# A change to a kernel

A Trainium2 kernel in raw Bass. Each change is traced through the code before it is run; then its result is given, and at the end why.

## The inputs

From the reference program:

~~~python
kernel_name = 'mk_conv_seq_d2_conv_nhwc512_r2_66afb5'
~~~

The reference program's inputs, by name, type and shape:

~~~text
x: float32 [2, 32, 32, 256]
L0_conv_gamma: float32 [256]
L0_conv_beta: float32 [256]
L0_conv_wq: float32 [256, 256]
L0_conv_bq: float32 [256]
L0_conv_wk: float32 [256, 256]
L0_conv_bk: float32 [256]
L0_conv_wv: float32 [256, 256]
L0_conv_bv: float32 [256]
L0_conv_wp: float32 [256, 256]
L0_conv_bp: float32 [256]
L1_conv_gn_gamma: float32 [256]
L1_conv_gn_beta: float32 [256]
L1_conv_wq: float32 [256, 256]
L1_conv_bq: float32 [256]
L1_conv_wk: float32 [256, 256]
L1_conv_bk: float32 [256]
L1_conv_wv: float32 [256, 256]
L1_conv_bv: float32 [256]
L1_conv_wo: float32 [256, 256]
L1_conv_bo: float32 [256]
~~~

## The kernel

This version passes the check below. Parts that the changes do not touch are left out, as marked.

~~~python
from contextlib import ExitStack
import concourse.bass as bass
from concourse import mybir
F32 = mybir.dt.float32
F32R = mybir.dt.float32r
ALU = mybir.AluOpType
ACT = mybir.ActivationFunctionType
AX_X = mybir.AxisListType.X
P = 128
GROUPS = 32
EPS = (1e-5, 1e-6)
BANK = 512
VECTORS = ("gamma", "beta", "bv", "bq", "bk", "bp")
WIDE = VECTORS[3:]
def two_attention_layers(nc, x, layers, vectors, out):
    IMAGES, N, C = x.shape
    LAYERS = len(layers)
    UNITS = IMAGES * LAYERS
    KC = C // P
    NB = N // P
    HALVES = N // BANK
    CHUNKS = UNITS * HALVES
    QB = BANK // P
    PER_GROUP = C // GROUPS
    WX = C + 2
    VX = 2 * C + 2
    SCALE = C ** -0.5
    NV = len(VECTORS)
    NR = NB // 2
    TQ = KC * HALVES
    RING = 4
    TILES = 12
    assert C == 256 and N == 1024 and IMAGES == 2 and LAYERS == 2
    x_rows = x.rearrange("b (p k) c -> b p k c", k=NB)
    vectors_of_layer = vectors.rearrange("(a l v) c -> a l v c", a=1, v=NV)
    out_rows = out.rearrange("b (p k) c -> b p k c", k=NB)
    def tile_of(c, kb):
        return (c * NB + kb) % TILES
    ring_order = [("t", 0, h, k) for h in range(HALVES) for k in range(KC)]
# ... lines 40 to 53 left out
    with ExitStack() as ctx:
        def sb(name, shape, dt=F32, stack=ctx):
            return stack.enter_context(nc.sbuf_tensor(name, shape, dt))
        def ps(name):
            return ctx.enter_context(nc.psum_tensor(name, [P, BANK], F32))
        def sem(name):
            return ctx.enter_context(nc.semaphore(name))
# ... lines 61 to 64 left out
        vec_cols = sb("vec_cols", [P, KC, LAYERS * NV])
# ... lines 66 to 69 left out
        U0, D0, NATT = 0, KC, KC + 1
        att = sb("att", [P, LAYERS, NATT])
        eps = sb("eps", [P, LAYERS])
        out_bias = sb("out_bias", [P, LAYERS, C])
        xraw = sb("xraw", [P, KC, N])
# ... lines 75 to 78 left out
        V = [sb(f"V{i}", [P, NB, VX], F32R) for i in range(2)]
        w_row = sb("w_row", [P, NB])
        R = sb("R", [P, BANK])
# ... lines 82 to 84 left out
        S = sb("S", [P, TILES, BANK])
        row_inv = sb("row_inv", [P, 2])
        bn = sb("bn", [P, KC, NR, 6])
# ... lines 88 to 97 left out
        gain = sb("gain", [P, KC])
        gain_mean = sb("gain_mean", [P, KC])
        shift = sb("shift", [P, KC])
        with ExitStack() as early:
            w_raw = {(l, k): sb(f"w_{k}{l}", [P, KC, C], stack=early)
                     for l in range(LAYERS) for k in ("wq", "wk", "wv", "wp")}
            vec_rows = sb("vec_rows", [LAYERS * NV, C], stack=early)
            wide = sb("wide", [P, LAYERS, len(WIDE), C], stack=early)
            wqT = sb("wqT", [P, LAYERS, KC, C], stack=early)
            wkT_bk = sb("wkT_bk", [P, LAYERS, KC, C + 1], stack=early)
            wvT = sb("wvT", [P, LAYERS, KC, C], stack=early)
            products = sb("products", [P, LAYERS, NATT, C], stack=early)
        P_hi = sb("P_hi", [P, TILES, BANK], F32R)
        P_lo = sb("P_lo", [P, TILES, BANK], F32R)
        ring = [ps(f"ring{i}") for i in range(RING)]
        O = [ps(f"O{i}") for i in range(2)]
        X = ps("X")
        Z = ps("Z")
        def bank_of(*tile):
            return ring[ring_place[tile] % RING]
        def output_bank(c, j):
            return bank_of("O", c, j) if ("O", c, j) in ring_place else O[j % 2]
        ld_x = [[sem(f"ld_x{b}_{r}") for r in range(NR)] for b in range(IMAGES)]
        ld_w = {(l, k): sem(f"ld_{k}{l}") for l in range(LAYERS) for k in ("wq", "wk", "wv", "wp")}
        ld_vec = sem("ld_vec")
        ld_wide = [sem(f"ld_wide{l}") for l in range(LAYERS)]
        stored = sem("stored")
        po_const = sem("po_const")
        po_bk = sem("po_bk")
# ... lines 127 to 134 left out
        pe_xT = sem("pe_xT")
# ... lines 136 to 144 left out
        ac_A = sem("ac_A")
        ac_Wx = sem("ac_Wx")
        ac_xT = sem("ac_xT")
        ac_xh = sem("ac_xh")
        ac_t = sem("ac_t")
        ac_V = sem("ac_V")
        ac_S = sem("ac_S")
# ... lines 152 to 155 left out
        dv_A = sem("dv_A")
        dv_Wx = sem("dv_Wx")
        dv_ob = sem("dv_ob")
        dv_att = sem("dv_att")
        dv_bn = sem("dv_bn")
        dv_stat = sem("dv_stat")
        dv_xn = sem("dv_xn")
# ... lines 163 to 171 left out
        AGGR, DEV, DEV2, VARC, VARE, R0SQ, RERR, RSTD, GAIN, GMUL, SHIFT = range(1, 12)
        STAT = SHIFT
        def count_R(c, kb):
            return c * (NB - 1) + kb
        block = ctx.enter_context(nc.Block())
        @block.sync
        def _(sp):
            def load_image(b):
                for r in range(NR):
                    sp.dma_start(xnat[:, b, 2 * r:2 * r + 2, :], x_rows[b, :, 2 * r:2 * r + 2, :]
                                 ).then_inc(ld_x[b][r], 16)
            def load_weights(l, names):
                for name in names:
                    sp.dma_start(w_raw[l, name][:], layers[l][name].rearrange("(k p) d -> p k d", p=P)
                                 ).then_inc(ld_w[l, name], 16)
            def load_wide(l):
                at = VECTORS.index(WIDE[0])
                sp.dma_start(wide[:, l], vectors_of_layer[:, l, at:at + len(WIDE), :].to_broadcast([P, len(WIDE), C])
                             ).then_inc(ld_wide[l], 16)
            load_image(0)
            load_weights(0, ("wq", "wk"))
            load_wide(0)
            load_weights(0, ("wv", "wp"))
            load_weights(1, ("wq", "wk", "wv", "wp"))
            load_wide(1)
            load_image(1)
            for u in range(UNITS - IMAGES, UNITS):
                for i in range(NB):
                    sp.wait_ge(dv_O, u * NB + i + 1)
                    sp.dma_start(out_rows[u % IMAGES, :, i, :], xnat[:, u % IMAGES, i, :]).then_inc(stored, 16)
            sp.wait_ge(stored, 16 * IMAGES * NB)
        @block.gpsimd
        def _(pool):
# ... lines 205 to 217 left out
            def power(v):
                pool.wait_ge(dv_stat, v * STAT + VARE)
                nc.gpsimd.tensor_tensor(r0[:], var_e[:], minus_half[:], ALU.pow).then_inc(po_r0, 1)
            def residual(u, i):
                pool.wait_ge(pe_xT, u * NR + i // 2 + 1)
                rows = xnat[:, u % IMAGES, i, :]
                nc.gpsimd.tensor_tensor(rows, rows, out_bias[:, u // IMAGES, :], ALU.add).then_inc(po_resid, 1)
            def p_low(c, kb):
                pool.wait_ge(ac_P, c * NB + kb + 1)
                tile = tile_of(c, kb)
                nc.gpsimd.tensor_tensor(P_lo[:, tile, :], S[:, tile, :], P_hi[:, tile, :].bitcast(F32), ALU.subtract
                                        ).then_inc(po_P, 1)
# ... lines 230 to 232 left out
                nc.gpsimd.tensor_copy(wkT_bk[:, l, :, C], vec_cols[:, :, l * NV + VECTORS.index("bk")]
                                      ).then_inc(po_bk, 1)
            power(0)
            pool.wait_ge(dv_ob, 1)
            for u in range(UNITS):
                for i in range(NB):
# ... lines 239 to 248 left out
        def _(act):
            act.dma_start(vec_rows[:], vectors).then_inc(ld_vec, 16)
            def raw_rows(v, r, bank):
                act.wait_ge(pe_xT, v * NR + r + 1)
                if v:
                    act.wait_ge(dv_xl, v * TQ)
                nc.scalar.copy(xraw[:, :, 2 * r * P:2 * (r + 1) * P], bank[:, :].rearrange("p (k n) -> p k n", k=KC)
                               ).then_inc(ac_xT, 1)
            def weight_transposed(l, n):
                bank, dst = ((O[0], wqT[:, l]), (O[1], wkT_bk[:, l, :, 0:C]), (X, wvT[:, l]))[n]
                act.wait_ge(pe_wT, 3 * l + n + 1)
                nc.scalar.copy(dst, bank[:, :].rearrange("p (k c) -> p k c", k=KC)).then_inc(ac_wT, 1)
            def A_high(l, k):
                bank = (ring if l == 0 else O)[k]
                act.wait_ge(pe_A, KC * l + k + 1)
                nc.scalar.activation(A_hi[:, l, k, :], bank[:, 0:C], ACT.Identity, scale=SCALE)
                nc.scalar.activation(Wx_hi[:, l, k, C:C + 1], bank[:, C:C + 1], ACT.Identity, scale=SCALE
                                     ).then_inc(ac_A, 1)
            def Wx_high(l, k):
                bank = ring[2 + k][:, 0:C] if l == 0 else X[:, k * C:(k + 1) * C]
                act.wait_ge(pe_Wx, KC * l + (k + 1 if l == 0 else KC))
                nc.scalar.copy(Wx_hi[:, l, k, 0:C], bank).then_inc(ac_Wx, 1)
            def xn_high(v, q):
                h, k = divmod(q, KC)
                if v:
                    act.wait_ge(pe_S, v * 2 * NB)
                act.wait_ge(dv_xn, v * TQ + q + 1)
                cols = slice(h * BANK, (h + 1) * BANK)
                nc.scalar.copy(xn_hi[:, k, cols], xraw[:, k, cols]).then_inc(ac_xh, 1)
            for r in range(NR):
                raw_rows(0, r, ring[r])
# ... lines 280 to 291 left out
            xn_high(0, 3)
            def t_high(u, h, k):
                act.wait_ge(pe_t, u * TQ + h * KC + k + 1)
                nc.scalar.activation(t_hi[:, k, h * BANK:(h + 1) * BANK], bank_of("t", u, h, k)[:], ACT.Identity,
                                     bias=att[:, u // IMAGES, U0 + k:U0 + k + 1]).then_inc(ac_t, 1)
            def v_high(u, m):
                if u >= 2:
                    act.wait_ge(pe_O, 2 * (u - 1) * QB)
                act.wait_ge(pe_V, u * NB + m + 1)
                nc.scalar.copy(V[u % 2][:, m, 0:C], bank_of("V", u, m)[:, 0:C]).then_inc(ac_V, 1)
            def score_copy(c, kb):
                if c * NB + kb >= TILES:
                    act.wait_ge(po_P, c * NB + kb - TILES + 1)
                act.wait_ge(pe_S, c * NB + kb + 1)
                nc.scalar.copy(S[:, tile_of(c, kb), :], bank_of("S", c, kb)[:]).then_inc(ac_S, 1)
            def exponentials(c, kb):
                if c * NB + kb >= TILES:
                    act.wait_ge(pe_O, ((c * NB + kb - TILES) // NB + 1) * QB)
                act.wait_ge(dv_D, c * NB + kb + 1)
                tile = tile_of(c, kb)
                nc.scalar.activation(P_hi[:, tile, :], S[:, tile, :], ACT.Exp)
                nc.scalar.activation(S[:, tile, :], S[:, tile, :], ACT.Exp).then_inc(ac_P, 1)
            for k in range(KC):
                t_high(0, 0, k)
            for k in range(KC):
                A_high(1, k)
            for k in range(KC):
                t_high(0, 1, k)
            for k in range(KC):
                Wx_high(1, k)
            for kb in range(NB):
# ... lines 323 to 328 left out
                score_copy(1, kb)
                if kb:
                    exponentials(0, kb - 1)
            for q in range(TQ):
                xn_high(1, q)
            exponentials(0, NB - 1)
            exponentials(1, 0)
            for k in range(KC):
                t_high(1, 0, k)
            for kb in range(1, 4):
                exponentials(1, kb)
            for u in range(1, UNITS):
                before, first, second = 2 * u - 1, 2 * u, 2 * u + 1
                more = u < UNITS - 1
# ... lines 343 to 378 left out
        def _(dve):
# ... lines 380 to 383 left out
            for l in range(LAYERS):
                nc.vector.memset(eps[:, l:l + 1], EPS[l])
                for wx in (Wx_hi, Wx_lo):
                    last = nc.vector.memset(wx[:, l, :, C + 1:WX].bitcast(F32), 0.0)
            last.then_inc(dv_const, 1)
            dve.wait_ge(dv_const, 1)
            def statistics_of(v, r):
                dve.wait_ge(ac_xT, v * NR + r + 1)
                for k in range(KC):
                    last = nc.vector.bn_stats(bn[:, k, r, :], xraw[:, k, 2 * r * P:2 * (r + 1) * P])
                last.then_inc(dv_bn, 1)
            def A_low(l, k):
                bank = (ring if l == 0 else O)[k]
                dve.wait_ge(ac_A, KC * l + k + 1)
                nc.vector.scalar_tensor_tensor(A_lo[:, l, k, :], bank[:, 0:C], SCALE,
                                               A_hi[:, l, k, :].bitcast(F32), ALU.mult, ALU.subtract)
                nc.vector.scalar_tensor_tensor(Wx_lo[:, l, k, C:C + 1], bank[:, C:C + 1], SCALE,
                                               Wx_hi[:, l, k, C:C + 1].bitcast(F32), ALU.mult, ALU.subtract
                                               ).then_inc(dv_A, 1)
            def Wx_low(l, k):
                bank = ring[2 + k][:, 0:C] if l == 0 else X[:, k * C:(k + 1) * C]
                dve.wait_ge(ac_Wx, KC * l + (k + 1 if l == 0 else KC))
                nc.vector.tensor_tensor(Wx_lo[:, l, k, 0:C], bank, Wx_hi[:, l, k, 0:C].bitcast(F32), ALU.subtract
                                        ).then_inc(dv_Wx, 1)
            def attention_vector(l, n):
                bq, bk = (wide[:, l, WIDE.index(name), :] for name in ("bq", "bk"))
                dve.wait_ge(ld_wide[l], 16)
                nc.vector.tensor_tensor_reduce(out=products[:, l, n, :], in0=w_raw[l, "wk"][:, n, :] if n < KC else bk,
                                               in1=bq, scale=SCALE, scalar=0.0, op0=ALU.mult, op1=ALU.add,
                                               accum_out=att[:, l, n:n + 1]).then_inc(dv_att, 1)
            def output_bias(l):
                dve.wait_ge(ld_wide[l], 16)
                dve.wait_ge(pe_ob, LAYERS)
                nc.vector.tensor_tensor(out_bias[:, l, :], Z[:, l * C:(l + 1) * C], wide[:, l, WIDE.index("bp"), :],
                                        ALU.add).then_inc(dv_ob, 1)
            def channel_statistics(v):
                dve.wait_ge(dv_bn, v * NR + NR)
                for k in range(KC):
                    last = nc.vector.bn_aggr(mv[:, k, :], bn[:, k, :, :].rearrange("p b s -> p (b s)"))
                last.then_inc(dv_stat, 1)
            def group_deviation(v):
                at = v * STAT
                dve.wait_ge(pe_gm, v + 1)
                nc.vector.tensor_copy(gmean[:], Z[:, 0:KC])
                dve.wait_ge(dv_stat, at + AGGR)
                nc.vector.tensor_tensor(dev[:], mv[:, :, 0], Z[:, 0:KC], ALU.subtract).then_inc(dv_stat, 1)
                dve.wait_ge(dv_stat, at + DEV)
                nc.vector.tensor_tensor(dev2[:], dev[:], dev[:], ALU.mult).then_inc(dv_stat, 1)
                dve.wait_ge(dv_stat, at + DEV2)
                nc.vector.tensor_tensor(var_c[:], dev2[:], mv[:, :, 1], ALU.add).then_inc(dv_stat, 1)
            def variance(v):
                dve.wait_ge(pe_gv, v + 1)
                nc.vector.tensor_scalar(var_e[:], Z[:, 0:KC], eps[:, v // IMAGES:v // IMAGES + 1], None, ALU.add
                                        ).then_inc(dv_stat, 1)
            def affine_map(v):
                at = v * STAT
                gamma, beta = (vec_cols[:, :, (v // IMAGES) * NV + n] for n in range(2))
                dve.wait_ge(po_r0, v + 1)
                nc.vector.tensor_tensor(r0sq[:], r0[:], r0[:], ALU.mult).then_inc(dv_stat, 1)
                dve.wait_ge(dv_stat, at + R0SQ)
                nc.vector.scalar_tensor_tensor(r_err[:], r0sq[:], -0.5, var_e[:], ALU.mult, ALU.mult
                                               ).then_inc(dv_stat, 1)
                dve.wait_ge(dv_stat, at + RERR)
                nc.vector.scalar_tensor_tensor(rstd[:], r_err[:], 1.5, r0[:], ALU.add, ALU.mult).then_inc(dv_stat, 1)
                dve.wait_ge(dv_stat, at + RSTD)
                nc.vector.tensor_tensor(gain[:], rstd[:], gamma, ALU.mult).then_inc(dv_stat, 1)
                dve.wait_ge(dv_stat, at + GAIN)
                nc.vector.tensor_tensor(gain_mean[:], gain[:], gmean[:], ALU.mult).then_inc(dv_stat, 1)
                dve.wait_ge(dv_stat, at + GMUL)
                nc.vector.tensor_tensor(shift[:], beta, gain_mean[:], ALU.subtract).then_inc(dv_stat, 1)
            def normalise(v, quarters=range(TQ)):
                dve.wait_ge(dv_stat, v * STAT + SHIFT)
                for q in quarters:
                    h, k = divmod(q, KC)
                    cols = slice(h * BANK, (h + 1) * BANK)
                    nc.vector.tensor_scalar(xraw[:, k, cols], xraw[:, k, cols], gain[:, k:k + 1], shift[:, k:k + 1],
                                            ALU.mult, ALU.add).then_inc(dv_xn, 1)
            def xn_low(v, q):
                h, k = divmod(q, KC)
                cols = slice(h * BANK, (h + 1) * BANK)
                dve.wait_ge(ac_xh, v * TQ + q + 1)
                nc.vector.tensor_tensor(xn_lo[:, k, cols], xraw[:, k, cols], xn_hi[:, k, cols].bitcast(F32),
                                        ALU.subtract).then_inc(dv_xl, 1)
# ... lines 467 to 470 left out
                statistics_of(0, r)
            channel_statistics(0)
            group_deviation(0)
            attention_vector(0, 0)
            variance(0)
            A_low(0, 0)
            A_low(0, 1)
            affine_map(0)
            normalise(0, range(0, 2))
            xn_low(0, 0)
            xn_low(0, 1)
            attention_vector(0, 1)
            normalise(0, range(2, 4))
            for k in range(KC):
                Wx_low(0, k)
            xn_low(0, 2)
            xn_low(0, 3)
            attention_vector(0, 2)
            def t_low(u, h, k):
                dve.wait_ge(ac_t, u * TQ + h * KC + k + 1)
                cols = slice(h * BANK, (h + 1) * BANK)
                nc.vector.scalar_tensor_tensor(t_lo[:, k, cols], bank_of("t", u, h, k)[:],
                                               att[:, u // IMAGES, U0 + k:U0 + k + 1],
                                               t_hi[:, k, cols].bitcast(F32), ALU.add, ALU.subtract).then_inc(dv_t, 1)
            def v_low(u, m):
                bank = bank_of("V", u, m)
                dve.wait_ge(ac_V, u * NB + m + 1)
                nc.vector.tensor_tensor(V[u % 2][:, m, C + 2:VX], bank[:, 0:C], V[u % 2][:, m, 0:C].bitcast(F32),
                                        ALU.subtract)
                nc.vector.tensor_scalar(w_row[:, m:m + 1], bank[:, C:C + 1], att[:, u // IMAGES, D0:D0 + 1], None,
                                        ALU.add).then_inc(dv_V, 1)
            def running_max(c, kb):
                dve.wait_ge(ac_S, c * NB + kb + 1)
                if kb > 1:
                    dve.wait_ge(dv_R, count_R(c, kb - 1))
                earlier = R[:] if kb > 1 else S[:, tile_of(c, 0), :]
                nc.vector.tensor_tensor(R[:], bank_of("S", c, kb)[:], earlier, ALU.max).then_inc(dv_R, 1)
            def query_shift(c):
                dve.wait_ge(pe_R, c + 1)
                nc.vector.tensor_reduce(neg_max[:], X[:, :].rearrange("p (j n) -> p j n", j=QB), AX_X, ALU.max,
                                        negate=True).then_inc(dv_max, 1)
                dve.wait_ge(dv_V, c // 2 * NB + (c % 2 + 1) * QB)
                w = w_row[:, (c % 2) * QB:(c % 2 + 1) * QB]
                dve.wait_ge(dv_max, c + 1)
                nc.vector.tensor_tensor(neg_less[:], neg_max[:], w, ALU.subtract).then_inc(dv_shift, 1)
                dve.wait_ge(dv_shift, 2 * c + 1)
                nc.vector.tensor_tensor(neg_shift[:], neg_less[:], w, ALU.add).then_inc(dv_shift, 1)
            def shifted(c, kb):
                dve.wait_ge(pe_M, c + 1)
                tile = S[:, tile_of(c, kb), :]
                nc.vector.tensor_tensor(tile, X[:], tile, ALU.add).then_inc(dv_D, 1)
            def output(c, j):
                n, bank = c * QB + j, output_bank(c, j)
                inv = row_inv[:, n % 2:n % 2 + 1]
                dve.wait_ge(pe_O, n + 1)
                nc.vector.reciprocal(inv, bank[:, C:C + 1]).then_inc(dv_inv, 1)
                dve.wait_ge(po_resid, n + 1)
                dve.wait_ge(dv_inv, n + 1)
                rows = xnat[:, (c // 2) % IMAGES, (c % 2) * QB + j, :]
                nc.vector.scalar_tensor_tensor(rows, bank[:, 0:C], inv, rows, ALU.mult, ALU.add).then_inc(dv_O, 1)
            for k in range(KC):
                t_low(0, 0, k)
            for k in range(KC):
                A_low(1, k)
            for k in range(KC):
                t_low(0, 1, k)
            for k in range(KC):
                Wx_low(1, k)
            for l in range(LAYERS):
                output_bias(l)
            for n in range(NATT):
                attention_vector(1, n)
            for kb in range(1, NB):
                running_max(0, kb)
                if kb <= NR:
# ... lines 546 to 558 left out
            for kb in range(1, NB):
                running_max(1, kb)
                if kb < NB - 1:
                    shifted(0, kb + 1)
                if kb == 3:
                    normalise(1)
            query_shift(1)
            for q in range(TQ):
                xn_low(1, q)
            for kb in range(3):
                shifted(1, kb)
            for k in range(KC):
                t_low(1, 0, k)
            for j in range(QB):
                output(0, j)
            for kb in range(3, 6):
                shifted(1, kb)
            for u in range(1, UNITS):
                before, first, second = 2 * u - 1, 2 * u, 2 * u + 1
# ... lines 578 to 602 left out
                for kb in range(1, NB):
# ... lines 604 to 606 left out
                        if more:
                            statistics_of(u + 1, 3)
                            channel_statistics(u + 1)
                    if more and kb == 4:
                        group_deviation(u + 1)
                    if more and kb == 6:
                        variance(u + 1)
                if more:
                    affine_map(u + 1)
# ... lines 616 to 642 left out
        def _(pe):
            def transpose_weight(l, n):
                name, bank = (("wq", O[0]), ("wk", O[1]), ("wv", X))[n]
                pe.wait_ge(ld_w[l, name], 16)
                if l:
                    pe.wait_ge(ac_wT, n + 1)
                elif name == "wv":
                    pe.wait_ge(dv_vec, 1)
                for kd in range(KC):
                    for kc in range(KC):
                        last = nc.tensor.transpose(bank[:, kd * C + kc * P:kd * C + (kc + 1) * P],
                                                   w_raw[l, name][:, kc, kd * P:(kd + 1) * P], ident[:])
                last.then_inc(pe_wT, 1)
            def A_product(l, mc):
                bank = (ring if l == 0 else O)[mc]
                pe.wait_ge(ac_wT, 3 * l + 2)
                pe.wait_ge(po_bk, l + 1)
                for kd in range(KC):
                    last = nc.tensor.matmul(bank[:, 0:C + 1], wqT[:, l, kd, mc * P:(mc + 1) * P],
                                            wkT_bk[:, l, kd, :], start=(kd == 0), stop=(kd == KC - 1))
                last.then_inc(pe_A, 1)
            def Wx_product(l, mc):
                pe.wait_ge(ac_wT, 3 * l + 3)
                pe.wait_ge(ld_w[l, "wp"], 16)
                bank = ring[2 + mc][:, 0:C] if l == 0 else X[:, mc * C:(mc + 1) * C]
                for kd in range(KC):
                    last = nc.tensor.matmul(bank, wvT[:, l, kd, mc * P:(mc + 1) * P],
                                            w_raw[l, "wp"][:, kd, :], start=(kd == 0), stop=(kd == KC - 1))
                last.then_inc(pe_Wx, 1)
            def output_bias(l):
                pe.wait_ge(ld_w[l, "wp"], 16)
                r = l * NV + VECTORS.index("bv")
                for kd in range(KC):
                    last = nc.tensor.matmul(Z[:, l * C:(l + 1) * C], vec_cols[:, kd, r:r + 1].to_broadcast([P, P]),
                                            w_raw[l, "wp"][:, kd, :], start=(kd == 0), stop=(kd == KC - 1))
                last.then_inc(pe_ob, 1)
            def transpose_rows(bank, v, r):
                for k in range(KC):
                    for i in range(2):
                        last = nc.tensor.transpose(bank[:, (2 * k + i) * P:(2 * k + i + 1) * P],
                                                   xnat[:, v % IMAGES, 2 * r + i, k * P:(k + 1) * P], ident[:])
                last.then_inc(pe_xT, 1)
            def mean_of_groups(v):
                pe.wait_ge(ac_xT, v * NR + NR)
                pe.wait_ge(dv_stat, v * STAT + AGGR)
                nc.tensor.matmul(Z[:, 0:KC], group_mean[:], mv[:, :, 0], start=True, stop=True).then_inc(pe_gm, 1)
            def variance_of_groups(v):
                pe.wait_ge(dv_stat, v * STAT + VARC)
                nc.tensor.matmul(Z[:, 0:KC], group_mean[:], var_c[:], start=True, stop=True).then_inc(pe_gv, 1)
            def keep_running(n):
                for _ in range(n):
                    nc.tensor.matmul(Z[:, 0:P], R[:, 0:P], R[:, 0:P], start=True, stop=True)
            pe.wait_ge(dv_ones, 1)
            keep_running(8)
            pe.wait_ge(po_const, 5)
            for r in range(NR):
                pe.wait_ge(ld_x[0][r], 16)
                transpose_rows(ring[r], 0, r)
                if r == 0:
                    pe.wait_ge(ld_vec, 16)
                    for k in range(KC):
                        last = nc.tensor.transpose(X[:, k * LAYERS * NV:(k + 1) * LAYERS * NV],
                                                   vec_rows[:, k * P:(k + 1) * P], ident[0:LAYERS * NV, 0:LAYERS * NV])
                    last.then_inc(pe_vec, 1)
                if r < NR - 1:
                    keep_running(2)
            transpose_weight(0, 0)
            transpose_weight(0, 1)
            transpose_weight(0, 2)
            mean_of_groups(0)
            A_product(0, 0)
            variance_of_groups(0)
            A_product(0, 1)
            transpose_weight(1, 0)
            transpose_weight(1, 1)
            for mc in range(KC):
                Wx_product(0, mc)
            for mc in range(KC):
                A_product(1, mc)
            def wait_for_bank(*tile):
                n = ring_place[tile] - RING
                if n < 0:
                    return
                kind, *at = ring_order[n]
                if kind == "t":
                    pe.wait_ge(dv_t, at[0] * TQ + at[1] * KC + at[2] + 1)
                elif kind == "V":
                    pe.wait_ge(dv_V, at[0] * NB + at[1] + 1)
                elif kind == "O":
                    pe.wait_ge(dv_O, at[0] * QB + at[1] + 1)
                elif at[1] == 0:
                    pe.wait_ge(ac_S, at[0] * NB + 1)
                else:
                    pe.wait_ge(dv_R, count_R(*at))
            def t_product(u, h, k):
                l = u // IMAGES
                if k == 0:
                    pe.wait_ge(dv_xl, u * TQ + (h + 1) * KC)
                if u == 0:
                    if h == 0:
                        pe.wait_ge(dv_A, KC)
                    else:
                        pe.wait_ge(dv_Wx, KC)
                wait_for_bank("t", u, h, k)
                bank = bank_of("t", u, h, k)
                cols = slice(h * BANK, (h + 1) * BANK)
                mine = slice(k * P, (k + 1) * P)
                for kc in range(KC):
                    nc.tensor.matmul(bank[:], A_lo[:, l, kc, mine], xn_hi[:, kc, cols], start=(kc == 0), stop=False)
                    nc.tensor.matmul(bank[:], A_hi[:, l, kc, mine], xn_lo[:, kc, cols], start=False, stop=False)
                    last = nc.tensor.matmul(bank[:], A_hi[:, l, kc, mine], xn_hi[:, kc, cols],
                                            start=False, stop=(kc == KC - 1))
                last.then_inc(pe_t, 1)
            def values(u, m):
                l = u // IMAGES
                wait_for_bank("V", u, m)
                pe.wait_ge(dv_xl, u * TQ + (m // QB + 1) * KC)
                bank = bank_of("V", u, m)[:, 0:WX]
                rows = slice(m * P, (m + 1) * P)
                for kc in range(KC):
                    nc.tensor.matmul(bank, xn_lo[:, kc, rows], Wx_hi[:, l, kc, :], start=(kc == 0), stop=False)
                    nc.tensor.matmul(bank, xn_hi[:, kc, rows], Wx_lo[:, l, kc, :], start=False, stop=False)
                    last = nc.tensor.matmul(bank, xn_hi[:, kc, rows], Wx_hi[:, l, kc, :],
                                            start=False, stop=(kc == KC - 1))
                last.then_inc(pe_V, 1)
            def scores(c, kb):
                u, h = divmod(c, 2)
                pe.wait_ge(dv_t, u * TQ + (h + 1) * KC)
                wait_for_bank("S", c, kb)
                bank = bank_of("S", c, kb)
                keys = slice(kb * P, (kb + 1) * P)
                cols = slice(h * BANK, (h + 1) * BANK)
                for kc in range(KC):
                    nc.tensor.matmul(bank[:], xn_lo[:, kc, keys], t_hi[:, kc, cols], start=(kc == 0), stop=False)
                    nc.tensor.matmul(bank[:], xn_hi[:, kc, keys], t_lo[:, kc, cols], start=False, stop=False)
                    last = nc.tensor.matmul(bank[:], xn_hi[:, kc, keys], t_hi[:, kc, cols],
                                            start=False, stop=(kc == KC - 1))
                last.then_inc(pe_S, 1)
            def next_rows(v, r):
                if r == 0:
                    pe.wait_ge(dv_stat, (v - 1) * STAT + VARE)
                    pe.wait_ge(dv_ob, LAYERS)
                else:
                    pe.wait_ge(ac_xT, v * NR + r)
                if v < IMAGES:
                    pe.wait_ge(ld_x[v][r], 16)
                else:
                    pe.wait_ge(dv_O, (v - IMAGES) * NB + 2 * r + 2)
                transpose_rows(Z, v, r)
            def maxima_by_query(c):
                pe.wait_ge(dv_R, count_R(c, NB - 1))
                if c:
                    pe.wait_ge(dv_D, c * NB)
                else:
                    pe.wait_ge(dv_Wx, LAYERS * KC)
                for j in range(QB):
                    last = nc.tensor.transpose(X[:, j * P:(j + 1) * P], R[:, j * P:(j + 1) * P], ident[:])
                last.then_inc(pe_R, 1)
            def shift_to_all(c):
                pe.wait_ge(dv_shift, 2 * c + 2)
                for j in range(QB):
                    last = nc.tensor.transpose(X[:, j * P:(j + 1) * P], neg_shift[:, j:j + 1].to_broadcast([P, P]),
                                               ident[:])
                last.then_inc(pe_M, 1)
            def attend(c, j, kb):
                v, tile, mine = V[(c // 2) % 2], tile_of(c, kb), slice(j * P, (j + 1) * P)
                bank = output_bank(c, j)
                nc.tensor.matmul(bank[:, 0:C + 2], P_hi[:, tile, mine], v[:, kb, 0:C + 2], start=(kb == 0), stop=False)
                nc.tensor.matmul(bank[:, 0:C], P_hi[:, tile, mine], v[:, kb, C + 2:VX], start=False, stop=False)
                last = nc.tensor.matmul(bank[:, 0:C + 2], P_lo[:, tile, mine], v[:, kb, 0:C + 2],
                                        start=False, stop=(kb == NB - 1))
                if kb == NB - 1:
                    last.then_inc(pe_O, 1)
            def wait_for_output_bank(c, j):
                if ("O", c, j) in ring_place:
                    wait_for_bank("O", c, j)
                elif c:
                    pe.wait_ge(dv_O, c * QB + j - 1)
                else:
                    pe.wait_ge(dv_A, LAYERS * KC)
            def attention(c, following, before_third, before_last):
                pe.wait_ge(po_P, (c + 1) * NB)
                for j in range(QB):
                    wait_for_output_bank(c, j)
                    for kb in range(NB):
                        attend(c, j, kb)
                    if j == 0:
                        maxima_by_query(following)
                    if j == 1:
                        shift_to_all(following)
                        before_third()
                    if j == 2:
                        before_last()
            def attention_by_keys(c, kb):
                pe.wait_ge(po_P, c * NB + kb + 1)
                for j in range(QB):
                    if kb == 0:
                        wait_for_output_bank(c, j)
                    attend(c, j, kb)
            for k in range(KC):
                t_product(0, 0, k)
            transpose_weight(1, 2)
            pe.wait_ge(dv_stat, VARE)
            for l in range(LAYERS):
                output_bias(l)
            for k in range(KC):
                t_product(0, 1, k)
            for mc in range(KC):
                Wx_product(1, mc)
            for kb in range(NB):
                scores(0, kb)
# ... lines 854 to 856 left out
                    mean_of_groups(1)
            for m in range(NB):
                values(0, m)
                if m == 3:
                    maxima_by_query(0)
                    variance_of_groups(1)
                if m == 6:
                    shift_to_all(0)
            for kb in range(NB):
                scores(1, kb)
            for kb in range(NB):
                attention_by_keys(0, kb)
                if kb == 1:
                    maxima_by_query(1)
                if kb == 3:
                    shift_to_all(1)
                if kb == 6:
                    for k in range(KC):
                        t_product(1, 0, k)
            for u in range(1, UNITS):
                before, first, second = 2 * u - 1, 2 * u, 2 * u + 1
                more = u < UNITS - 1
                def second_half():
                    for k in range(KC):
                        t_product(u, 1, k)
                def third_rows():
                    if more:
                        next_rows(u + 1, 2)
                def next_first_half():
                    if more:
                        for k in range(KC):
                            t_product(u + 1, 0, k)
# ... lines 889 to 895 left out
                for kb in range(NB):
                    scores(second, kb)
                    if kb == 0 and more:
                        next_rows(u + 1, 3)
                    if more and kb == 3:
                        mean_of_groups(u + 1)
                    if more and kb == 5:
                        variance_of_groups(u + 1)
                attention(first, second, lambda: None, next_first_half)
            for kb in range(NB):
# ... lines 906 to 911 left out
def kernel(**inputs):
# ... lines 913 to 918 left out
    def dram(name, a):
        a = _np.ascontiguousarray(a)
        arrays[f"in_{name}"] = a
        return nc.dram_tensor(f"in_{name}", a.shape, _mybir.dt.from_np(a.dtype), kind="ExternalInput").ap()
# ... lines 923 to 925 left out
    out = nc.dram_tensor("out_0", inputs["x"].shape, _mybir.dt.float32, kind="ExternalOutput").ap()
# ... lines 927 to 931 left out
~~~

## The check

Each version is built for the chip and then run in the instruction-level simulator with its race detector on. The run must end, and the outputs must be finite and agree with the reference within bounds. A version can fail by a data race, a semaphore race, a deadlock, NaN or inf, wrong values, a read of memory that it has not written, or a refusal by the build. The simulator fills memory that was never written with NaN and refuses most reads of bytes that still belong to an earlier tile.

## Change 1, to the kernel above

~~~diff
--- before.py
+++ after.py
@@ -11,7 +11,6 @@
 EPS = (1e-5, 1e-6)
 BANK = 512
 VECTORS = ("gamma", "beta", "bv", "bq", "bk", "bp")
-WIDE = VECTORS[3:]
 def two_attention_layers(nc, x, layers, vectors, out):
     IMAGES, N, C = x.shape
     LAYERS = len(layers)
@@ -31,9 +30,9 @@
     RING = 4
     TILES = 12
     assert C == 256 and N == 1024 and IMAGES == 2 and LAYERS == 2
-    x_rows = x.rearrange("b (p k) c -> b p k c", k=NB)
+    x_rows = x.rearrange("b (k p) c -> b p k c", k=NB)
     vectors_of_layer = vectors.rearrange("(a l v) c -> a l v c", a=1, v=NV)
-    out_rows = out.rearrange("b (p k) c -> b p k c", k=NB)
+    out_rows = out.rearrange("b (k p) c -> b p k c", k=NB)
     def tile_of(c, kb):
         return (c * NB + kb) % TILES
     ring_order = [("t", 0, h, k) for h in range(HALVES) for k in range(KC)]
@@ -102,11 +101,10 @@
             w_raw = {(l, k): sb(f"w_{k}{l}", [P, KC, C], stack=early)
                      for l in range(LAYERS) for k in ("wq", "wk", "wv", "wp")}
             vec_rows = sb("vec_rows", [LAYERS * NV, C], stack=early)
-            wide = sb("wide", [P, LAYERS, len(WIDE), C], stack=early)
+            bp_rows = sb("bp_rows", [P, LAYERS, C], stack=early)
             wqT = sb("wqT", [P, LAYERS, KC, C], stack=early)
             wkT_bk = sb("wkT_bk", [P, LAYERS, KC, C + 1], stack=early)
             wvT = sb("wvT", [P, LAYERS, KC, C], stack=early)
-            products = sb("products", [P, LAYERS, NATT, C], stack=early)
         P_hi = sb("P_hi", [P, TILES, BANK], F32R)
         P_lo = sb("P_lo", [P, TILES, BANK], F32R)
         ring = [ps(f"ring{i}") for i in range(RING)]
@@ -120,7 +118,7 @@
         ld_x = [[sem(f"ld_x{b}_{r}") for r in range(NR)] for b in range(IMAGES)]
         ld_w = {(l, k): sem(f"ld_{k}{l}") for l in range(LAYERS) for k in ("wq", "wk", "wv", "wp")}
         ld_vec = sem("ld_vec")
-        ld_wide = [sem(f"ld_wide{l}") for l in range(LAYERS)]
+        ld_bp = sem("ld_bp")
         stored = sem("stored")
         po_const = sem("po_const")
         po_bk = sem("po_bk")
@@ -145,6 +143,7 @@
         ac_A = sem("ac_A")
         ac_Wx = sem("ac_Wx")
         ac_xT = sem("ac_xT")
+        ac_xn = sem("ac_xn")
         ac_xh = sem("ac_xh")
         ac_t = sem("ac_t")
         ac_V = sem("ac_V")
@@ -156,7 +155,6 @@
         dv_A = sem("dv_A")
         dv_Wx = sem("dv_Wx")
         dv_ob = sem("dv_ob")
-        dv_att = sem("dv_att")
         dv_bn = sem("dv_bn")
         dv_stat = sem("dv_stat")
         dv_xn = sem("dv_xn")
@@ -184,16 +182,12 @@
                 for name in names:
                     sp.dma_start(w_raw[l, name][:], layers[l][name].rearrange("(k p) d -> p k d", p=P)
                                  ).then_inc(ld_w[l, name], 16)
-            def load_wide(l):
-                at = VECTORS.index(WIDE[0])
-                sp.dma_start(wide[:, l], vectors_of_layer[:, l, at:at + len(WIDE), :].to_broadcast([P, len(WIDE), C])
-                             ).then_inc(ld_wide[l], 16)
             load_image(0)
-            load_weights(0, ("wq", "wk"))
-            load_wide(0)
-            load_weights(0, ("wv", "wp"))
+            load_weights(0, ("wq", "wk", "wv", "wp"))
             load_weights(1, ("wq", "wk", "wv", "wp"))
-            load_wide(1)
+            for l in range(LAYERS):
+                sp.dma_start(bp_rows[:, l], vectors_of_layer[:, l, VECTORS.index("bp"), :].to_broadcast([P, C])
+                             ).then_inc(ld_bp, 16)
             load_image(1)
             for u in range(UNITS - IMAGES, UNITS):
                 for i in range(NB):
@@ -252,6 +246,8 @@
                 act.wait_ge(pe_xT, v * NR + r + 1)
                 if v:
                     act.wait_ge(dv_xl, v * TQ)
+                else:
+                    act.wait_ge(dv_bn, r + 1)
                 nc.scalar.copy(xraw[:, :, 2 * r * P:2 * (r + 1) * P], bank[:, :].rearrange("p (k n) -> p k n", k=KC)
                                ).then_inc(ac_xT, 1)
             def weight_transposed(l, n):
@@ -262,17 +258,28 @@
                 bank = (ring if l == 0 else O)[k]
                 act.wait_ge(pe_A, KC * l + k + 1)
                 nc.scalar.activation(A_hi[:, l, k, :], bank[:, 0:C], ACT.Identity, scale=SCALE)
+                cols = 1 if k < KC - 1 else 2
+                nc.scalar.activation(att[:, l, k:k + cols], bank[:, C + 1:C + 1 + cols], ACT.Identity, scale=SCALE)
                 nc.scalar.activation(Wx_hi[:, l, k, C:C + 1], bank[:, C:C + 1], ACT.Identity, scale=SCALE
                                      ).then_inc(ac_A, 1)
             def Wx_high(l, k):
                 bank = ring[2 + k][:, 0:C] if l == 0 else X[:, k * C:(k + 1) * C]
                 act.wait_ge(pe_Wx, KC * l + (k + 1 if l == 0 else KC))
                 nc.scalar.copy(Wx_hi[:, l, k, 0:C], bank).then_inc(ac_Wx, 1)
+            def normalise(v, q):
+                h, k = divmod(q, KC)
+                act.wait_ge(dv_stat, v * STAT + SHIFT)
+                cols = slice(h * BANK, (h + 1) * BANK)
+                nc.scalar.activation(xraw[:, k, cols], xraw[:, k, cols], ACT.Identity, bias=shift[:, k:k + 1],
+                                     scale=gain[:, k:k + 1]).then_inc(ac_xn, 1)
             def xn_high(v, q):
                 h, k = divmod(q, KC)
                 if v:
                     act.wait_ge(pe_S, v * 2 * NB)
-                act.wait_ge(dv_xn, v * TQ + q + 1)
+                if v == 1:
+                    act.wait_ge(ac_xn, q + 1)
+                else:
+                    act.wait_ge(dv_xn, (v - (v > 1)) * TQ + q + 1)
                 cols = slice(h * BANK, (h + 1) * BANK)
                 nc.scalar.copy(xn_hi[:, k, cols], xraw[:, k, cols]).then_inc(ac_xh, 1)
             for r in range(NR):
@@ -311,12 +318,11 @@
                 tile = tile_of(c, kb)
                 nc.scalar.activation(P_hi[:, tile, :], S[:, tile, :], ACT.Exp)
                 nc.scalar.activation(S[:, tile, :], S[:, tile, :], ACT.Exp).then_inc(ac_P, 1)
-            for k in range(KC):
-                t_high(0, 0, k)
+            for h in range(HALVES):
+                for k in range(KC):
+                    t_high(0, h, k)
             for k in range(KC):
                 A_high(1, k)
-            for k in range(KC):
-                t_high(0, 1, k)
             for k in range(KC):
                 Wx_high(1, k)
             for kb in range(NB):
@@ -329,14 +335,18 @@
                 score_copy(1, kb)
                 if kb:
                     exponentials(0, kb - 1)
+            exponentials(0, NB - 1)
             for q in range(TQ):
-                xn_high(1, q)
-            exponentials(0, NB - 1)
-            exponentials(1, 0)
-            for k in range(KC):
-                t_high(1, 0, k)
+                normalise(1, q)
+                if q:
+                    xn_high(1, q - 1)
+                if q == 2:
+                    exponentials(1, 0)
+            xn_high(1, TQ - 1)
             for kb in range(1, 4):
                 exponentials(1, kb)
+            for k in range(KC):
+                t_high(1, 0, k)
             for u in range(1, UNITS):
                 before, first, second = 2 * u - 1, 2 * u, 2 * u + 1
                 more = u < UNITS - 1
@@ -388,9 +398,13 @@
             last.then_inc(dv_const, 1)
             dve.wait_ge(dv_const, 1)
             def statistics_of(v, r):
-                dve.wait_ge(ac_xT, v * NR + r + 1)
+                if v:
+                    dve.wait_ge(ac_xT, v * NR + r + 1)
+                else:
+                    dve.wait_ge(pe_xT, r + 1)
                 for k in range(KC):
-                    last = nc.vector.bn_stats(bn[:, k, r, :], xraw[:, k, 2 * r * P:2 * (r + 1) * P])
+                    rows = xraw[:, k, 2 * r * P:2 * (r + 1) * P] if v else ring[r][:, 2 * k * P:2 * (k + 1) * P]
+                    last = nc.vector.bn_stats(bn[:, k, r, :], rows)
                 last.then_inc(dv_bn, 1)
             def A_low(l, k):
                 bank = (ring if l == 0 else O)[k]
@@ -405,17 +419,11 @@
                 dve.wait_ge(ac_Wx, KC * l + (k + 1 if l == 0 else KC))
                 nc.vector.tensor_tensor(Wx_lo[:, l, k, 0:C], bank, Wx_hi[:, l, k, 0:C].bitcast(F32), ALU.subtract
                                         ).then_inc(dv_Wx, 1)
-            def attention_vector(l, n):
-                bq, bk = (wide[:, l, WIDE.index(name), :] for name in ("bq", "bk"))
-                dve.wait_ge(ld_wide[l], 16)
-                nc.vector.tensor_tensor_reduce(out=products[:, l, n, :], in0=w_raw[l, "wk"][:, n, :] if n < KC else bk,
-                                               in1=bq, scale=SCALE, scalar=0.0, op0=ALU.mult, op1=ALU.add,
-                                               accum_out=att[:, l, n:n + 1]).then_inc(dv_att, 1)
             def output_bias(l):
-                dve.wait_ge(ld_wide[l], 16)
+                dve.wait_ge(ld_bp, LAYERS * 16)
                 dve.wait_ge(pe_ob, LAYERS)
-                nc.vector.tensor_tensor(out_bias[:, l, :], Z[:, l * C:(l + 1) * C], wide[:, l, WIDE.index("bp"), :],
-                                        ALU.add).then_inc(dv_ob, 1)
+                nc.vector.tensor_tensor(out_bias[:, l, :], Z[:, l * C:(l + 1) * C], bp_rows[:, l, :], ALU.add
+                                        ).then_inc(dv_ob, 1)
             def channel_statistics(v):
                 dve.wait_ge(dv_bn, v * NR + NR)
                 for k in range(KC):
@@ -471,21 +479,18 @@
                 statistics_of(0, r)
             channel_statistics(0)
             group_deviation(0)
-            attention_vector(0, 0)
             variance(0)
-            A_low(0, 0)
-            A_low(0, 1)
             affine_map(0)
             normalise(0, range(0, 2))
+            A_low(0, 0)
             xn_low(0, 0)
+            A_low(0, 1)
             xn_low(0, 1)
-            attention_vector(0, 1)
             normalise(0, range(2, 4))
             for k in range(KC):
                 Wx_low(0, k)
             xn_low(0, 2)
             xn_low(0, 3)
-            attention_vector(0, 2)
             def t_low(u, h, k):
                 dve.wait_ge(ac_t, u * TQ + h * KC + k + 1)
                 cols = slice(h * BANK, (h + 1) * BANK)
@@ -530,16 +535,14 @@
                 nc.vector.scalar_tensor_tensor(rows, bank[:, 0:C], inv, rows, ALU.mult, ALU.add).then_inc(dv_O, 1)
             for k in range(KC):
                 t_low(0, 0, k)
-            for k in range(KC):
-                A_low(1, k)
-            for k in range(KC):
-                t_low(0, 1, k)
-            for k in range(KC):
-                Wx_low(1, k)
             for l in range(LAYERS):
                 output_bias(l)
-            for n in range(NATT):
-                attention_vector(1, n)
+            for k in range(KC):
+                t_low(0, 1, k)
+            for k in range(KC):
+                A_low(1, k)
+            for k in range(KC):
+                Wx_low(1, k)
             for kb in range(1, NB):
                 running_max(0, kb)
                 if kb <= NR:
@@ -560,18 +563,20 @@
                 running_max(1, kb)
                 if kb < NB - 1:
                     shifted(0, kb + 1)
-                if kb == 3:
-                    normalise(1)
             query_shift(1)
-            for q in range(TQ):
+            for q in range(2):
                 xn_low(1, q)
-            for kb in range(3):
+            for kb in range(2):
                 shifted(1, kb)
-            for k in range(KC):
-                t_low(1, 0, k)
+            for q in range(2, TQ):
+                xn_low(1, q)
+            for kb in range(2, 4):
+                shifted(1, kb)
             for j in range(QB):
                 output(0, j)
-            for kb in range(3, 6):
+                if j in (1, 3):
+                    t_low(1, 0, j // 2)
+            for kb in range(4, 6):
                 shifted(1, kb)
             for u in range(1, UNITS):
                 before, first, second = 2 * u - 1, 2 * u, 2 * u + 1
@@ -607,9 +612,9 @@
                         if more:
                             statistics_of(u + 1, 3)
                             channel_statistics(u + 1)
-                    if more and kb == 4:
+                    if more and kb == 5:
                         group_deviation(u + 1)
-                    if more and kb == 6:
+                    if more and kb == 7:
                         variance(u + 1)
                 if more:
                     affine_map(u + 1)
@@ -658,8 +663,16 @@
                 pe.wait_ge(ac_wT, 3 * l + 2)
                 pe.wait_ge(po_bk, l + 1)
                 for kd in range(KC):
-                    last = nc.tensor.matmul(bank[:, 0:C + 1], wqT[:, l, kd, mc * P:(mc + 1) * P],
-                                            wkT_bk[:, l, kd, :], start=(kd == 0), stop=(kd == KC - 1))
+                    nc.tensor.matmul(bank[:, 0:C + 1], wqT[:, l, kd, mc * P:(mc + 1) * P],
+                                     wkT_bk[:, l, kd, :], start=(kd == 0), stop=(kd == KC - 1))
+                bq = l * NV + VECTORS.index("bq")
+                for kd in range(KC):
+                    last = nc.tensor.matmul(bank[:, C + 1:C + 2], wkT_bk[:, l, kd, mc * P:(mc + 1) * P],
+                                            vec_cols[:, kd, bq:bq + 1], start=(kd == 0), stop=(kd == KC - 1))
+                if mc == KC - 1:
+                    for kd in range(KC):
+                        last = nc.tensor.matmul(bank[:, C + 2:C + 3], wkT_bk[:, l, kd, C:C + 1].to_broadcast([P, P]),
+                                                vec_cols[:, kd, bq:bq + 1], start=(kd == 0), stop=(kd == KC - 1))
                 last.then_inc(pe_A, 1)
             def Wx_product(l, mc):
                 pe.wait_ge(ac_wT, 3 * l + 3)
@@ -693,7 +706,7 @@
                 for _ in range(n):
                     nc.tensor.matmul(Z[:, 0:P], R[:, 0:P], R[:, 0:P], start=True, stop=True)
             pe.wait_ge(dv_ones, 1)
-            keep_running(8)
+            keep_running(4)
             pe.wait_ge(po_const, 5)
             for r in range(NR):
                 pe.wait_ge(ld_x[0][r], 16)
@@ -704,21 +717,19 @@
                         last = nc.tensor.transpose(X[:, k * LAYERS * NV:(k + 1) * LAYERS * NV],
                                                    vec_rows[:, k * P:(k + 1) * P], ident[0:LAYERS * NV, 0:LAYERS * NV])
                     last.then_inc(pe_vec, 1)
-                if r < NR - 1:
-                    keep_running(2)
             transpose_weight(0, 0)
+            keep_running(1)
             transpose_weight(0, 1)
+            mean_of_groups(0)
             transpose_weight(0, 2)
-            mean_of_groups(0)
+            variance_of_groups(0)
             A_product(0, 0)
-            variance_of_groups(0)
             A_product(0, 1)
             transpose_weight(1, 0)
             transpose_weight(1, 1)
             for mc in range(KC):
                 Wx_product(0, mc)
-            for mc in range(KC):
-                A_product(1, mc)
+            transpose_weight(1, 2)
             def wait_for_bank(*tile):
                 n = ring_place[tile] - RING
                 if n < 0:
@@ -841,12 +852,13 @@
                     attend(c, j, kb)
             for k in range(KC):
                 t_product(0, 0, k)
-            transpose_weight(1, 2)
             pe.wait_ge(dv_stat, VARE)
             for l in range(LAYERS):
                 output_bias(l)
             for k in range(KC):
                 t_product(0, 1, k)
+            for mc in range(KC):
+                A_product(1, mc)
             for mc in range(KC):
                 Wx_product(1, mc)
             for kb in range(NB):
@@ -857,10 +869,10 @@
                     mean_of_groups(1)
             for m in range(NB):
                 values(0, m)
-                if m == 3:
+                if m == 2:
                     maxima_by_query(0)
                     variance_of_groups(1)
-                if m == 6:
+                if m == 5:
                     shift_to_all(0)
             for kb in range(NB):
                 scores(1, kb)
@@ -870,9 +882,8 @@
                     maxima_by_query(1)
                 if kb == 3:
                     shift_to_all(1)
-                if kb == 6:
-                    for k in range(KC):
-                        t_product(1, 0, k)
+            for k in range(KC):
+                t_product(1, 0, k)
             for u in range(1, UNITS):
                 before, first, second = 2 * u - 1, 2 * u, 2 * u + 1
                 more = u < UNITS - 1
@@ -897,9 +908,9 @@
                     scores(second, kb)
                     if kb == 0 and more:
                         next_rows(u + 1, 3)
-                    if more and kb == 3:
+                    if more and kb == 4:
                         mean_of_groups(u + 1)
-                    if more and kb == 5:
+                    if more and kb == 6:
                         variance_of_groups(u + 1)
                 attention(first, second, lambda: None, next_first_half)
             for kb in range(NB):
~~~

### Trace

1. Hunks in order.
- `WIDE` goes, and `x_rows`/`out_rows` become `(k p)`.
- `wide` and `products` go, `bp_rows` [128,2,256] arrives. `ld_wide` becomes `ld_bp`, `dv_att` goes, `ac_xn` arrives.
- SP loads are reordered.
- `raw_rows(0,r)` waits on `dv_bn`. `A_high` writes `att` from bank columns 257 and 258. ACT gains `normalise`, and the counts in `xn_high` change.
- The ACT order of `t_high`, `A_high`, `exponentials` and `xn_high` changes.
- `statistics_of(0,r)` reads `ring[r]`. `attention_vector` goes. DVE order changes, and its `normalise(1)` goes.
- `A_product` gains matmuls with one column. PE moves `mean_of_groups`, `variance_of_groups`, `transpose_weight(1,2)`, `A_product(1)` and `t_product(1,0)`. Several loop points shift by one.

2. Does the row relabelling change results? Load and store both use `(k p)`, so row k*128+p sits at partition p, slot k both ways. Group statistics sum over all rows, and attention is indifferent to a consistent row order. Closed by the matching `out_rows` line.

3. Are the new `att` values right? `wkT_bk[p,kd,c]` holds wk[c, kd*128+p], so the matmul with `vec_cols[:, kd, bq]` gives the sum over d of wk[c,d]*bq[d], for c in block mc. The third group gives bk·bq in every partition. `A_high` with k=0 copies one column (257) to att 0. With k=1, `cols` = 2, so 257:259 go to att 1:3, and D0 = 2 gets the product. SCALE is applied once, as before.

4. Do the extra `start=True` groups spoil columns 0:257? They share the bank, but each group ends before the next opens. The Trainium skill's PSUM page says such a start clears bits, not data, and no later matmul adds to the earlier columns. The data stay readable. 259 fp32 columns fit 512. A [128,1] moving operand and a broadcast stationary are ordinary, the latter as in `output_bias`.

5. Are `vec_cols` ready when PE reads them? `transpose_weight(0,2)` waits `dv_vec` ≥ 1 and precedes `A_product(0,0)`; `po_bk` covers the bk column.

6. `att` readers: PE `t_product(0,0,0)` waits `dv_A` ≥ 2, `A_low` waits `ac_A`, and the increment sits on the activation after the att write on the FIFO ACT queue. ACT's `t_high` waits `pe_t`, hence a semaphore chain. For layer 1, DVE's `A_low(1,1)` waits `ac_A` ≥ 4 and PE passes a `dv_A` ≥ 4 chain through the output bank or the following scores. `w_row` reads att 2 after the same `A_low`.

7. Image 0 statistics: DVE waits `pe_xT` ≥ r+1, reads `ring[r]` columns 0:256 and 256:512, matching the `(k n)` layout. ACT waits `dv_bn` ≥ r+1 before reading the same bank, so no two-engine collision. PE's next write to ring[0] is `A_product(0,0)`, after `mean_of_groups(0)` with `ac_xT` ≥ 4 and `dv_stat` ≥ 1 (after all four `dv_bn`). Both readers are covered.

8. Start-up order. PE: transposes (0,0), (0,1), mean, (0,2), variance, A(0,0), A(0,1). DVE: `group_deviation` needs `pe_gm`, giving VARC = 4; then variance, affine, normalise, A_low. None of the DVE items before `variance_of_groups` need `A_product`. Z: the deviation reads finish by VARC, and `keep_running(1)` precedes the mean. `transpose_weight(1,2)` into X waits `ac_wT` ≥ 3, so X has been copied out. The ACT lines 280 to 291 are left out; the new DVE order accepts A_high before xn_high.

9. Layer 1 preparation: t(0,0) uses ring 0,1 after `dv_A` ≥ 2; t(0,1) uses ring 2,3 after `dv_Wx` ≥ 2. A(1) in O[0], O[1] waits `ac_wT` ≥ 5; Wx(1) in X waits 6. ACT runs t_high(0,0), (0,1), A_high, Wx_high, the same order. DVE runs t_low(0,0), output_bias, t_low(0,1), A_low, Wx_low; PE emits the bias before t(0,1). No cycle. `ld_bp` receives 16 twice and its reader waits 32, the full sum. The broadcast source is [1,256] to [128,256].

10. Early buffers share space with `P_hi`/`P_lo`. The first P_hi write waits `dv_D`, which follows `pe_M` and DVE's `output_bias`; PE's A(1) and Wx(1) come before that. Closed by `dve.wait_ge(pe_M, c + 1)` and `act.wait_ge(dv_D, ...)`, since PE's `pe_M` increment comes after A(1) and Wx(1) in program order.

11. ACT `normalise(1,q)`: waits `dv_stat` ≥ 22, so DVE has finished reading raw `xraw`. `xn_high(1,q)` waits `ac_xn` ≥ q+1, a real wait on the same engine. DVE's `dv_xn` is 4 after image 0, so v=2 needs 5 to 8 and v=3 needs 9 to 12: `(v - 1)*4 + q + 1` matches. The next `affine_map(2)` overwrites `gain` after `xn_low(1,3)` waited `ac_xh` ≥ 8, which follows every ACT normalise.

12. Is there a cycle around exponentials(1,0)? ACT: exp(0,7), n0, n1, x0, n2, x1, exp(1,0), n3, x2, x3, exp(1,1..3), t_high. DVE: query_shift(1), xl0, xl1, shifted(1,0), (1,1), xl2, xl3, shifted 2,3, outputs. exp(1,0) needs `dv_D` ≥ 9, which needs xl0 and xl1 (x0, x1 already issued) and `pe_M` ≥ 2, which PE reaches at kb=3 with `po_P` ≥ 4. PE's maxima(1) needs `dv_D` ≥ 8 and `dv_R` ≥ 14, met earlier. t(1,0) needs `dv_xl` ≥ 6. t_low(1,0,0) follows output(0,1), whose `pe_O` is given before PE starts t(1,0). No cycle.

13. Later loop: PE mean after scores kb=4, variance after kb=6; DVE deviation after running_max 5, variance after 7. Deviation needs scores 5, emitted after the mean; the mean needs channel statistics, which came no later than kb=4 in the passing code. The variance matmul needs deviation at 5; DVE's variance at 7 needs scores 7, emitted after it. The Pool lines placing `power(u+1)` are left out; a Pool wait ahead of `p_low(first,3)` could matter, but nothing printed shows it.

14. `maxima_by_query(0)` at m=2 needs `dv_R` ≥ 7, independent of values. `variance_of_groups(1)` there needs `dv_stat` ≥ 15, and `shift_to_all(0)` at m=5 needs v_low 0 to 3, already fed. DVE lines 546 to 558 are left out, so the placement of `group_deviation(1)` is not visible.

15. No printed line gives a failure. The residual risk is a cycle in left-out order (steps 13, 14). The riskiest new access is DVE and ACT both reading `ring[r]`, closed by `act.wait_ge(dv_bn, r + 1)` and the `dv_stat` wait in `mean_of_groups`. The forecast is that the version passes.

Verdict before the run: it passes the check (chance of passing: 83 in 100).

### Result

The version passed the check. It also gave the right result on a Trainium2 chip.

## Why change 1 passed

A near version failed with a data race:

~~~text
PsumBankConflict: PSUM bank conflict (core 0): DVE READ(ring0) and the earlier Activation READ(ring0) both use PSUM bank 0, partitions 0-31, and nothing orders them: the earlier instruction is Activation instruction #2 and engine DVE is only synchronized with Activation instructions through #0.
Prior Instruction I-321 : ACT TensorCopy wait:S[pe_xT]>=1 out=[dt.float32@xraw_set:[[2048, 128], [1024, 2], [1, 256]]] in=[dt.float32@ring0_set:[[512, 128], [1, 512]]]  update:S[ac_xT]++1
Current Instruction I-1004 : DVE BNStats wait:S[pe_xT]>=1 out=[dt.float32@bn_set:[[48, 128], [1, 6]]] in=[dt.float32@ring0_set:[[512, 128], [1, 256]]] 
~~~

From that version to this one:

~~~diff
--- before.py
+++ after.py
@@ -247,4 +247,6 @@
                 if v:
                     act.wait_ge(dv_xl, v * TQ)
+                else:
+                    act.wait_ge(dv_bn, r + 1)
                 nc.scalar.copy(xraw[:, :, 2 * r * P:2 * (r + 1) * P], bank[:, :].rearrange("p (k n) -> p k n", k=KC)
                                ).then_inc(ac_xT, 1)
~~~

The easiest place to break was the new double reading of `ring[r]`. Before the change, `statistics_of(0, r)` waited on `ac_xT` and read `xraw`, so ACT alone read the bank. Now `bn_stats` reads `ring[r]` after `dve.wait_ge(pe_xT, r + 1)`, and ACT's `raw_rows(0, r)` copies the same bank after a wait on the same `pe_xT` count. That shared wait orders both after PE, but not against each other.

The line that orders them is `act.wait_ge(dv_bn, r + 1)`. `dv_bn` rises once per `r`, on the second `bn_stats`, so ACT starts only after DVE has finished both halves of the bank. PE's later rewrite, `A_product(0, 0)`, follows `mean_of_groups(0)`, which waits `ac_xT` ≥ 4 and `dv_stat` ≥ 1.

The near version lacks only that wait. Its message names the pair: I-321, an ACT TensorCopy of `ring0` waiting `S[pe_xT]>=1`, and I-1004, a DVE BNStats of `ring0` with the same wait, unordered.

The deciding rule is in the Trainium skill's PSUM page and in the message: two engines may not access one bank and quadrant at once, reads against reads included. The page reports a hardware error and mostly wrong data; the near version on a chip is not run here. The passing version also gave the right result on a chip.

The trace in hindsight. The forecast was right. Step 7 decided it: "ACT waits `dv_bn` ≥ r+1 before reading the same bank", with the PE rewrite held by `ac_xT` ≥ 4 and `dv_stat` ≥ 1. Step 15 named this access as the riskiest, and the near version's message confirms it.

Recounting gives the same 22 for `dv_stat`, 14 and 7 for `dv_R`, 9 for `dv_D`, 6 for `dv_xl` and 32 for `ld_bp`.

Steps 8, 13 and 14 rested partly on left-out lines: the ACT order at start-up, the Pool order around `power`, and the place of `group_deviation(1)`. The pass settles that these close no cycle in this version.

To carry over. When a statistic is moved from an SBUF copy to the PSUM bank that another engine is copying out, check for a wait between the two readers: a shared wait on the producer does not order them, and two reads of one bank and quadrant can collide.
